# Layer 2 message product moved from seven fp32 block products to a three-product float32r split, with new staging of the squared adjacency and the transposed mask

A Trainium2 kernel in Tile, reviewed for correctness before it was run.

## The reference

~~~python
import numpy as np
import jax
import jax.numpy as jnp
def _softmax(x, axis=-1):
    return jax.nn.softmax(x, axis=axis)
def _gelu(x):
    return jax.nn.gelu(x, approximate=True)
def _silu(x):
    return jax.nn.silu(x)
def _sigmoid(x):
    return jax.nn.sigmoid(x)
def _layernorm(x, axis=-1, eps=1e-5):
    m = jnp.mean(x, axis=axis, keepdims=True)
    v = jnp.var(x, axis=axis, keepdims=True)
    return (x - m) / jnp.sqrt(v + eps)
def _scatter_add(tgt, idx, src, axis=0):
    return tgt.at[idx].add(src)
def _segment_sum(src, seg, n):
    return jax.ops.segment_sum(src, seg, n)
kernel_name = 'mk_adj_preln_d4_adj_128_4bd874'
def setup_inputs(seed: int = 0):
    np.random.seed(seed)
    _w = jnp.asarray
    def _rec_inputs():
        import jax
        import jax.numpy as jnp
        _gk = jax.random.key(seed)
        x = -0.000125 + 0.9999 * jax.random.normal(jax.random.fold_in(_gk, 1), (32, 512, 128), jnp.float32)
        _a = jax.random.bernoulli(jax.random.fold_in(_gk, 2), 0.0625, (512, 512))
        _a = jnp.logical_or(_a, jnp.swapaxes(_a, -1, -2))
        _a = jnp.logical_or(_a, jnp.eye(512, dtype=bool))
        _af = _a.astype(jnp.float32)
        _af = _af * jax.random.uniform(jax.random.fold_in(_gk, 3), (512, 512), jnp.float32, 0.05, 0.999837)
        adj = _af
        return x, adj
    x, adj = _rec_inputs()
    def _L0_gnn_setup():
        import jax, jax.numpy as jnp
        import numpy as np
        NEG = -9000000000000000.0
        key = jax.random.key(seed)
        k1, k2, k3, k4 = jax.random.split(key, 4)
        B, N, F_in, F_out, MAX_E = (16384, 16, 128, 128, 256)
        inp = jax.random.normal(k1, (B, N, F_in), dtype=jnp.float32)
        adj = jax.random.uniform(k2, (N, N), dtype=jnp.float32)
        limit = 1.414 * np.sqrt(6.0 / (F_in + F_out))
        W = jax.random.uniform(k3, (2, F_in, F_out), dtype=jnp.float32, minval=-limit, maxval=limit)
        e = jnp.ones((1, MAX_E), dtype=jnp.float32)
        stdv = 1.0 / np.sqrt(F_out)
        bias = jax.random.uniform(k4, (F_out,), dtype=jnp.float32, minval=-stdv, maxval=stdv)
        return {'input': inp, 'adj': adj, 'W': W, 'e': e, 'bias': bias}
    _L0_gnn_all = _L0_gnn_setup()
    _L0_gnn_in = {k: v for k, v in _L0_gnn_all.items() if k in ('W', 'e', 'bias', )}
    del _L0_gnn_all
    def _L1_gnn_setup():
        import jax, jax.numpy as jnp
        import numpy as np
        B, N, F_IN, F_OUT, ORDERS = (32, 2048, 128, 128, 2)
        NUM_MATRICES = 2 * ORDERS + 1
        def _cheb_hops(x0, A, orders):
            hops = []
            x1 = jnp.einsum('bnf,nw->bwf', x0, A)
            hops.append(x1)
            xk_1, xk_2 = (x1, x0)
            for _ in range(2, orders + 1):
                x2 = 2.0 * jnp.einsum('bnf,nw->bwf', xk_1, A) - xk_2
                hops.append(x2)
                xk_1, xk_2 = (x2, xk_1)
            return hops
        key = jax.random.key(seed)
        k1, k2, k3, k4, k5 = jax.random.split(key, 5)
        X = jax.random.normal(k1, (B, N, F_IN), dtype=jnp.float32)
        A1 = jax.random.uniform(k2, (N, N), dtype=jnp.float32) * (2.0 / N)
        A2 = jax.random.uniform(k3, (N, N), dtype=jnp.float32) * (2.0 / N)
        stdv = 1.0 / np.sqrt(F_OUT)
        Theta1 = jax.random.uniform(k4, (F_IN * NUM_MATRICES, F_OUT), dtype=jnp.float32, minval=-stdv, maxval=stdv)
        bias = jax.random.uniform(k5, (F_OUT,), dtype=jnp.float32, minval=-stdv, maxval=stdv)
        return {'X': X, 'A1': A1, 'A2': A2, 'Theta1': Theta1, 'bias': bias}
    _L1_gnn_all = _L1_gnn_setup()
    _L1_gnn_in = {k: v for k, v in _L1_gnn_all.items() if k in ('Theta1', 'bias', )}
    del _L1_gnn_all
    def _L2_gnn_setup():
        import jax, jax.numpy as jnp
        import numpy as np
        N, D, B = (8192, 128, 2)
        key = jax.random.key(seed)
        ks = jax.random.split(key, 9)
        H = jax.random.normal(ks[0], (B, N, D), dtype=jnp.float32)
        A = jax.random.uniform(ks[1], (N, N), dtype=jnp.float32)
        coeff = jax.random.uniform(ks[2], (N, N), dtype=jnp.float32) / N
        s_d = 1.0 / np.sqrt(D)
        s_2d = 1.0 / np.sqrt(2 * D)
        psi_w = jax.random.normal(ks[3], (D, D), dtype=jnp.float32) * s_d
        psi_b = jnp.zeros((D,), dtype=jnp.float32)
        phi1_w = jax.random.normal(ks[4], (2 * D, D), dtype=jnp.float32) * s_2d
        phi1_b = jnp.zeros((D,), dtype=jnp.float32)
        phi2_w = jax.random.normal(ks[5], (D, D), dtype=jnp.float32) * s_d
        phi2_b = jnp.zeros((D,), dtype=jnp.float32)
        return {'H': H, 'A': A, 'coeff': coeff, 'psi_w': psi_w, 'psi_b': psi_b, 'phi1_w': phi1_w, 'phi1_b': phi1_b, 'phi2_w': phi2_w, 'phi2_b': phi2_b}
    _L2_gnn_all = _L2_gnn_setup()
    _L2_gnn_in = {k: v for k, v in _L2_gnn_all.items() if k in ('psi_w', 'psi_b', 'phi1_w', 'phi1_b', 'phi2_w', 'phi2_b', )}
    del _L2_gnn_all
    def _L3_gnn_setup():
        import jax, jax.numpy as jnp
        import numpy as np
        B, N, D = (4, 8192, 128)
        key = jax.random.key(seed)
        kx, ka, kq, kk, kv = jax.random.split(key, 5)
        x = jax.random.normal(kx, (B, N, D), dtype=jnp.float32)
        mask = (jax.random.uniform(ka, (N, N)) < 0.05).astype(jnp.float32)
        A_shape = jnp.clip(mask + jnp.eye(N, dtype=jnp.float32), 0.0, 1.0)
        q = jax.random.normal(kq, (D, D), dtype=jnp.float32)
        k = jax.random.normal(kk, (D, D), dtype=jnp.float32)
        v = jax.random.normal(kv, (D, D), dtype=jnp.float32)
        return {'x': x, 'A_shape': A_shape, 'q': q, 'k': k, 'v': v}
    _L3_gnn_all = _L3_gnn_setup()
    _L3_gnn_in = {k: v for k, v in _L3_gnn_all.items() if k in ('q', 'k', 'v', )}
    del _L3_gnn_all
    return {
        "x": x,
        "adj": adj,
        "L0_gnn_W": _L0_gnn_in["W"],
        "L0_gnn_e": _L0_gnn_in["e"],
        "L0_gnn_bias": _L0_gnn_in["bias"],
        "L1_gnn_Theta1": _L1_gnn_in["Theta1"],
        "L1_gnn_bias": _L1_gnn_in["bias"],
        "L2_gnn_psi_w": _L2_gnn_in["psi_w"],
        "L2_gnn_psi_b": _L2_gnn_in["psi_b"],
        "L2_gnn_phi1_w": _L2_gnn_in["phi1_w"],
        "L2_gnn_phi1_b": _L2_gnn_in["phi1_b"],
        "L2_gnn_phi2_w": _L2_gnn_in["phi2_w"],
        "L2_gnn_phi2_b": _L2_gnn_in["phi2_b"],
        "L3_gnn_q": _L3_gnn_in["q"],
        "L3_gnn_k": _L3_gnn_in["k"],
        "L3_gnn_v": _L3_gnn_in["v"],
    }
def reference(x, adj, L0_gnn_W, L0_gnn_e, L0_gnn_bias, L1_gnn_Theta1, L1_gnn_bias, L2_gnn_psi_w, L2_gnn_psi_b, L2_gnn_phi1_w, L2_gnn_phi1_b, L2_gnn_phi2_w, L2_gnn_phi2_b, L3_gnn_q, L3_gnn_k, L3_gnn_v):
    import jax
    import jax.numpy as jnp
    def _L0_gnn_ref(input, adj, W, e, bias):
        import jax, jax.numpy as jnp
        import numpy as np
        NEG = -9000000000000000.0
        h0 = jnp.einsum('bnf,fg->bng', input, W[0])
        h1 = jnp.einsum('bnf,fg->bng', input, W[1])
        m = adj > 0
        idx = jnp.cumsum(m.reshape(-1).astype(jnp.int32)) - 1
        vals = e[0][idx].reshape(adj.shape)
        A = jnp.where(m, vals, jnp.float32(NEG))
        A = jax.nn.softmax(A, axis=1)
        M = jnp.eye(adj.shape[0], dtype=A.dtype)
        out = jnp.einsum('ij,bjg->big', A * M, h0) + jnp.einsum('ij,bjg->big', A * (1.0 - M), h1)
        return out + bias[None, None, :]
    def _L1_gnn_ref(X, A1, A2, Theta1, bias):
        import jax, jax.numpy as jnp
        import numpy as np
        B, N, F_IN, F_OUT, ORDERS = (32, 2048, 128, 128, 2)
        NUM_MATRICES = 2 * ORDERS + 1
        def _cheb_hops(x0, A, orders):
            hops = []
            x1 = jnp.einsum('bnf,nw->bwf', x0, A)
            hops.append(x1)
            xk_1, xk_2 = (x1, x0)
            for _ in range(2, orders + 1):
                x2 = 2.0 * jnp.einsum('bnf,nw->bwf', xk_1, A) - xk_2
                hops.append(x2)
                xk_1, xk_2 = (x2, xk_1)
            return hops
        xs = [X] + _cheb_hops(X, A1, ORDERS) + _cheb_hops(X, A2, ORDERS)
        x = jnp.stack(xs, axis=2)
        b, n = (X.shape[0], X.shape[1])
        x = x.reshape(b, n, -1)
        out = jax.nn.relu(x @ Theta1 + bias)
        return out
    def _L2_gnn_ref(H, A, coeff, psi_w, psi_b, phi1_w, phi1_b, phi2_w, phi2_b):
        import jax, jax.numpy as jnp
        import numpy as np
        N, D, B = (8192, 128, 2)
        weights = coeff * A
        features = jax.nn.relu(jnp.einsum('bnd,de->bne', H, psi_w) + psi_b)
        messages = jnp.einsum('nm,bnd->bmd', weights, features)
        phi_in = jnp.concatenate((messages, H), axis=-1)
        h = jax.nn.relu(jnp.einsum('bnk,kd->bnd', phi_in, phi1_w) + phi1_b)
        return jnp.einsum('bnd,de->bne', h, phi2_w) + phi2_b
    def _L3_gnn_ref(x, A_shape, q, k, v):
        import jax, jax.numpy as jnp
        import numpy as np
        B, N, D = (4, 8192, 128)
        input_dimension = x.shape[-1]
        Q = x @ q
        K = x @ k
        A = jnp.einsum('bnd,bmd->bnm', Q, K)
        A = A / jnp.sqrt(jnp.float32(input_dimension))
        A = jnp.tanh(A / 8.0) * 8.0
        A = jnp.exp(A) * A_shape
        A = A / jnp.sum(A, axis=-1, keepdims=True)
        out = A @ x @ v
        return out
    h = jnp.maximum(_layernorm(x, axis=-1), 0.0)
    x = x + _L0_gnn_ref(h, adj, L0_gnn_W, L0_gnn_e, L0_gnn_bias)
    h = jnp.maximum(_layernorm(x, axis=-1), 0.0)
    x = x + _L1_gnn_ref(h, adj, adj, L1_gnn_Theta1, L1_gnn_bias)
    h = jnp.maximum(_layernorm(x, axis=-1), 0.0)
    x = x + _L2_gnn_ref(h, adj, adj, L2_gnn_psi_w, L2_gnn_psi_b, L2_gnn_phi1_w, L2_gnn_phi1_b, L2_gnn_phi2_w, L2_gnn_phi2_b)
    h = jnp.maximum(_layernorm(x, axis=-1), 0.0)
    x = x + _L3_gnn_ref(h, adj, L3_gnn_q, L3_gnn_k, L3_gnn_v)
    return x
~~~

## The kernel before

This version passed the check below.

Parts that the change does not touch are left out, as marked.

~~~python
import math
from contextlib import ExitStack
import concourse.bass as bass
import concourse.tile as tile
from concourse import mybir
from concourse.masks import make_identity
from concourse._compat import with_exitstack
F32 = mybir.dt.float32
F16 = mybir.dt.float16
BF16 = mybir.dt.bfloat16
AF = mybir.ActivationFunctionType
OP = mybir.AluOpType
AX = mybir.AxisListType
P = 128
QR = 32
NQR = P // QR
NEG = 9000000000000000.0
EPS = 1e-5
@with_exitstack
def kernel_body(
    ctx: ExitStack,
    tc: tile.TileContext,
    x: bass.AP,
    adj: bass.AP,
    w_l0: bass.AP,
    e_l0: bass.AP,
    bias_l0: bass.AP,
    theta: bass.AP,
    bias_l1: bass.AP,
    psi_w: bass.AP,
    psi_b: bass.AP,
    phi1_w: bass.AP,
    phi1_b: bass.AP,
    phi2_w: bass.AP,
    phi2_b: bass.AP,
    q_w: bass.AP,
    k_w: bass.AP,
    v_w: bass.AP,
    out: bass.AP,
):
    nc = tc.nc
    B, N, D = x.shape
    NT = N // P
    NE = e_l0.shape[1]
    NK = NE // P
    NQ = B // 2
    const = ctx.enter_context(tc.tile_pool(name="const", bufs=1))
    xpool = ctx.enter_context(tc.tile_pool(name="xpool", bufs=NQ // 4))
    stats = ctx.enter_context(tc.tile_pool(name="stats", bufs=NQ + 2))
    psum = ctx.enter_context(tc.tile_pool(name="psum", bufs=8, space=bass.MemoryType.PSUM))
    work = ctx.enter_context(tc.tile_pool(name="work", bufs=4))
    bounce = ctx.enter_context(tc.tile_pool(name="bounce", bufs=4, space=bass.MemoryType.DRAM))
    def bank(name):
        return psum.tile([P, 512], F32, tag="bank", name=name)
# ... lines 55 to 58 left out
    def square_tile(name):
        return const.tile([P, NT, N], F32, tag="square", name=name, bufs=4)
    def crossed(ap):
        return ap.rearrange("p (a b c) -> p b a c", a=NT, b=NQR)
    def split(ap):
        return ap.rearrange("p (a b c) -> p a b c", a=NT, b=NQR)
    def load_crossed(dst, src):
        for b in range(NQR):
            tc.keep_in_program_order(
                nc.sync.dma_start(dst[:, b, :], src.rearrange("(a b c) w -> b a c w", a=NT, c=QR)[b]))
    adj_s = square_tile("adj_s")
    adj_r = adj.rearrange("(t p) j -> p t j", p=P)
    for t in range(NT):
        (nc.scalar if t % 2 else nc.sync).dma_start(adj_s[:, t, :], adj_r[:, t, :])
    xq, xt = [], []
    def x_tile(pool, bufs):
        x = pool.tile([P, 2, 2, NT, D], F32, tag="x", name=f"x_{len(xq)}", bufs=bufs)
        xq.append(x)
        xt.extend([x[:, 0], x[:, 1]])
    for _ in range(NQ // 4):
        x_tile(xpool, NQ // 4)
    def load_x(b):
        return nc.sync.dma_start(xt[b // 2][:, b % 2], x[b].rearrange("(t p) f -> p t f", p=P))
    def load_rows(ap, name):
        o = ap.shape[0] // P
        w = const.tile([P, o, ap.shape[1]], F32, name=name)
        nc.sync.dma_start(w, ap.rearrange("(o f) g -> f o g", f=P))
        return w
    def load_bcast(ap, name):
        w = const.tile([P, D], F32, name=name)
        nc.sync.dma_start(w, bass.AP(tensor=ap.tensor, offset=ap.offset, ap=[[0, P], [1, D]]))
        return w
    def spread(w, n):
# ... lines 92 to 96 left out
    ecol = const.tile([P, NK], F32, name="ecol")
    nc.sync.dma_start(ecol, e_l0.rearrange("o (k p) -> p (o k)", p=P))
    elast = const.tile([P, 1], F32, name="elast")
    nc.sync.dma_start(elast, bass.AP(tensor=e_l0.tensor, offset=e_l0.offset + NE - 1, ap=[[0, P], [1, 1]]))
    for b in range(2, 4):
        load_x(b)
    w0 = const.tile([P, 2, D], F32, name="w0")
    nc.sync.dma_start(w0, w_l0.rearrange("o f g -> f o g"))
    b0 = load_bcast(bias_l0, "b0")
    for b in range(4, B // 2):
# ... lines 107 to 112 left out
    phi1b = const.tile([P, 1], F32, name="phi1b")
    nc.sync.dma_start(phi1b, phi1_b.rearrange("(p o) -> p o", o=1))
    phi2 = load_rows(phi2_w, "phi2")[:, 0, :]
    phi2b = load_bcast(phi2_b, "phi2b")
    vw = load_rows(v_w, "vw")[:, 0, :]
    last = ctx.enter_context(tc.tile_pool(name="last", bufs=1))
    prep_scope = ExitStack()
    prep = prep_scope.enter_context(tc.tile_pool(name="prep", bufs=1))
    by_source = tc.manual_schedule(engines={mybir.EngineType.PE, mybir.EngineType.DVE,
                                            mybir.EngineType.Activation, mybir.EngineType.Pool})
    by_source.__enter__()
    cols = prep.tile([P, N], F16, name="cols")
    nc.gpsimd.iota(cols, pattern=[[1, N]], base=0, channel_multiplier=0,
                   allow_small_or_imprecise_dtypes=True)
    rows = prep.tile([P, NT], F32, name="rows")
    nc.gpsimd.iota(rows, pattern=[[P, NT]], base=0, channel_multiplier=1,
                   allow_small_or_imprecise_dtypes=True)
    ident = const.tile([P, P], F32, name="ident")
    make_identity(nc, ident)
    eps = const.tile([P, 1], F32, name="eps")
    nc.vector.memset(eps, EPS)
    nc.scalar.activation(prep.tile([P, 1], F32, name="powers"), eps, AF.Exp)
    minus_half = const.tile([P, NT, 2], F32, name="minus_half")
    nc.vector.memset(minus_half, -0.5)
    ones = const.tile([P, P], F32, name="ones")
    nc.vector.memset(ones, 1.0)
    known = prep.tile([P, NT, 2], F16, name="known")
    nc.vector.tensor_copy(known[:, :, 1], rows)
    upto = prep.tile([P, NT, N], F16, name="upto")
    for t in range(NT):
        nc.vector.tensor_scalar(upto[:, t, :], cols, rows[:, t : t + 1], None, OP.is_ge)
    shift, scale = {}, {}
    def ln_stats(q):
        for _ in stats_steps(q):
            pass
    def early_stats(q, whole):
        st = stats.tile([P, NT, 2, 3], F32, tag="bn", name=f"bn_{q}", bufs=4)
        sd = stats.tile([P, NT, 2], F32, tag="sd", name=f"sd_{q}", bufs=4)
        rs = stats.tile([P, NT, 2], F32, tag="rs", name=f"rs_{q}")
        sh = stats.tile([P, NT, 2], F32, tag="sh", name=f"sh_{q}")
        shift[q] = sh.rearrange("p k e -> p (k e)")
        scale[q] = rs.rearrange("p k e -> p (k e)")
        for b in range(2):
            for k in range(2 * b, 2 * b + 2):
                t = 2 * k % NT
                nc.vector.bn_stats(st[:, k].rearrange("p e s -> p (e s)"),
                                   xt[q][:, b, t : t + 2, :].rearrange("p t f -> p f t"))
            if whole and b == 0:
                yield
                continue
            half = slice(0 if whole else 2 * b, 2 * b + 2)
            nc.gpsimd.tensor_scalar(sd[:, half], st[:, half, :, 2], 1.0 / D, EPS, OP.mult, OP.add)
            nc.gpsimd.tensor_scalar(sh[:, half], st[:, half, :, 1], -1.0, None, OP.mult)
            nc.gpsimd.tensor_tensor(rs[:, half], sd[:, half], minus_half[:, half], OP.pow)
            nc.gpsimd.tensor_mul(sh[:, half], sh[:, half], rs[:, half])
            yield
    def stats_steps(q):
        st = stats.tile([P, NT, 2, 3], F32, tag="bn", name=f"bn_{q}", bufs=4)
# ... lines 171 to 175 left out
        sd = stats.tile([P, NT, 2], F32, tag="sd", name=f"sd_{q}", bufs=4)
        rs = stats.tile([P, NT, 2], F32, tag="rs", name=f"rs_{q}")
        sh = stats.tile([P, NT, 2], F32, tag="sh", name=f"sh_{q}")
        nc.scalar.activation(sd, st[:, :, :, 2], AF.Sqrt, bias=eps, scale=1.0 / D)
        yield
        nc.vector.reciprocal(rs, sd)
        nc.vector.scalar_tensor_tensor(sh, st[:, :, :, 1], -1.0, rs, OP.mult, OP.mult)
        shift[q] = sh.rearrange("p k e -> p (k e)")
        scale[q] = rs.rearrange("p k e -> p (k e)")
    def normed_tile(q):
        return work.tile([P, 2, NT, D], F32, tag="h", name=f"h_{q}", bufs=3)
    def normed_steps(q, h):
        for b in range(2):
            for t in range(NT):
                i = b * NT + t
                nc.scalar.activation(h[:, b, t, :], xt[q][:, b, t, :], AF.Relu,
                                     bias=shift[q][:, i : i + 1], scale=scale[q][:, i : i + 1])
                yield
    def normed(q):
        h = normed_tile(q)
        for _ in normed_steps(q, h):
            pass
        return h
    def feature_major(name):
        return work.tile([P, NQR, 2, P], F32, tag="hT", name=name, bufs=4)
    def pe_steps(h, name, hT, copy=nc.scalar.copy):
        ps = [bank(f"p_{name}_{b}") for b in range(2)]
        for b in range(2):
            for t in range(NT):
                nc.tensor.transpose(ps[b][:, blk(t)], h[:, b, t, :], ident)
        yield
        for b, p in enumerate(ps):
            (copy[b] if isinstance(copy, tuple) else copy)(
                hT[:, :, b, :].rearrange("p b (a c) -> p b a c", c=QR), crossed(p))
            yield
    def transposed(h, name):
        done = {}
        for _ in turn_steps(h, name, done):
            pass
        return done[name]
    def turn_steps(h, name, done):
        hb = late.tile([P, NQR, 2, NT, QR], F32, tag="hb", name=f"hb_{name}", bufs=2)
        for b in range(2):
            nc.vector.transpose(hb[:, :, b].rearrange("p j t r -> p t j r"),
                                h[:, b].rearrange("p t (j c) -> p t j c", c=QR))
            yield
        d = bounce.tile([NQR, QR, NQR, 2 * P], F32, tag="d", name=f"d_{name}")
        hT = feature_major(name)
        held = tc.keep_in_program_order if name.startswith("hT0") else lambda step: step
        for i in range(NQR):
            held(nc.sync.dma_start(d[:, :, i, :].rearrange("j c e -> c j e"),
                                   hb[i * QR : (i + 1) * QR].rearrange("c j b t r -> c j (b t r)")))
        held(nc.sync.dma_start(hT.rearrange("p i b n -> p (i b n)"), d.rearrange("j c i e -> (j c) (i e)")))
        done[name] = hT
    H = N // 2
    sums = {}
    def sum_steps(mat, name, eng=nc.gpsimd):
        a11, a12 = mat[:, 0:2, 0:H], mat[:, 2:4, 0:H]
        a21, a22 = mat[:, 0:2, H:N], mat[:, 2:4, H:N]
        extra = const.tile([P, 3, 2, H], F32, tag="sums", name=f"sums_{name}", bufs=2)
        s1, s2, s4 = extra[:, 0], extra[:, 1], extra[:, 2]
        sums[name] = {1: a11, 2: a12, 3: s4, 4: a22, 5: s1, 6: s2, 7: a21}
        for out, op, p, q in ((s1, OP.add, a21, a22), (s2, OP.subtract, s1, a11),
                              (a21, OP.subtract, a11, a21), (s4, OP.subtract, a12, s2)):
            tc.keep_in_program_order(eng.tensor_tensor(out, p, q, op))
            yield
    def att_copies(*which):
        for j, half, copy in which:
            copy(attT[:, j, half * H : half * H + H], pt[j][:, half * H : half * H + H])
    def att_sums():
        a11, a12 = attT[:, 0:2, 0:H], attT[:, 2:4, 0:H]
        a21, a22 = attT[:, 0:2, H:N], attT[:, 2:4, H:N]
        extra = const.tile([P, 3, 2, H], F32, tag="sums", name="sums_att", bufs=2)
        s1, s2, s4 = extra[:, 0], extra[:, 1], extra[:, 2]
        sums["att"] = {1: a11, 2: a12, 3: s4, 4: a22, 5: s1, 6: s2, 7: a21}
        yield
        for out, p, bank_of, half, first in ((s1, a21, 2, 1, False), (s2, s1, 0, 0, False),
                                             (a21, a21, 0, 0, True), (s4, s2, 2, 0, True)):
            for k in range(2):
                b = pt[bank_of + k][:, half * H : half * H + H]
                if out is s1:
                    nc.vector.tensor_add(out[:, k], b, p[:, k])
                elif first:
                    nc.vector.tensor_sub(out[:, k], b, p[:, k])
                else:
                    nc.vector.tensor_sub(out[:, k], p[:, k], b)
            yield
    def right_blocks(half, name, engs):
        right = {}
        for _ in right_steps(half, name, engs, right):
            pass
        return right
    def right_steps(half, name, engs, right):
        b11, b12, b21, b22 = half(0, 0), half(0, 1), half(1, 0), half(1, 1)
        if len(b11.shape) == 4:
            t = [work.tile([P, 2, 2, D], F32, tag="rt", name=f"rt_{name}_{i}", bufs=6) for i in range(4)]
        else:
            t = []
            for i in range(2):
                two = work.tile([P, 2, 2, D], F32, tag="rt", name=f"rt_{name}_{i}", bufs=6)
                t += [two[:, 0], two[:, 1]]
        right.update({1: b11, 2: b21, 3: b22, 4: t[3], 5: t[0], 6: t[1], 7: t[2]})
        for i, (p, q) in enumerate(((b12, b11), (b22, t[0]), (b22, b12), (b21, t[1]))):
            engs[i].tensor_sub(t[i], p, q)
            yield
    ORDER = ((1, "a", True), (6, "c", True), (5, "d", True), (7, "c", False), (2, "a", False),
             (4, "c", False), (3, "d", False))
    ORDER0 = (ORDER[0], ORDER[4]) + ORDER[1:4] + ORDER[5:]
    def products(name, form, left, right, evict, order=ORDER, on=lambda k, p: p):
        banks = {}
        for k, g, first in order:
            if first:
                banks[g] = bank(f"p_{name}_{g}")
            form(on(k, banks[g]), left[k], right[k], first)
            evict(k, banks[g])
            yield
    def by_feature(p, a, b, first):
        for k in range(2):
            nc.tensor.matmul(p[:, :H], b[:, k, :], a[:, k, :], start=(first and k == 0),
                             stop=(k == 1), skip_group_check=True)
    def by_token(p, a, b, first):
        for i in range(2):
            for k in range(2):
                nc.tensor.matmul(p[:, i * 2 * D : (i + 1) * 2 * D], a[:, k, blk(i)], b[:, k],
                                 start=(first and i == 0 and k == 0), stop=(k == 1),
                                 skip_group_check=True)
    def u_tile(name):
        return work.tile([P, 2, H], F32, tag="u", name=f"u_{name}", bufs=3)
    def mixed(name, left, right, dst):
        m1 = dst[:, 0, H:], dst[:, 1, :H], dst[:, 1, H:]
        def evict(k, p):
            p = p[:, :H]
            if k == 1:
                nc.scalar.copy(m1[0], p)
            elif k == 6:
                nc.vector.tensor_add(m1[1], p, m1[0])
            elif k == 7:
                nc.vector.tensor_add(m1[2], p, m1[0])
            elif k == 5:
                return
            elif k == 2:
                nc.scalar.copy(dst[:, 0, :H], p)
            elif k == 4:
                nc.vector.tensor_add(dst[:, 0, H:], p, m1[0])
            elif k == 3:
                nc.vector.tensor_add(dst[:, 1, :H], p, m1[1])
        def evict2(k, p):
            evict(k, p)
            if k == 5:
                held.append(p)
            if k == 7:
                nc.vector.tensor_add(dst[:, 1, H:], held[0][:, :H], m1[2])
        held = []
        return products(name, by_feature, left, right, evict2)
    def at(hT, b):
        return lambda t: hT[:, t, b, :]
    def columns(xT):
        return lambda t: xT[:, blk(t)]
    def projected(name, *terms):
        p = bank(name)
        for t in range(NT):
            for i, (hT, w) in enumerate(terms):
                nc.tensor.matmul(p[:, blk(t)], hT(t), w, start=(i == 0),
                                 stop=(i == len(terms) - 1))
        return tiles(p)
    def quad_tile(name):
        return work.tile([P, 2, 2 * N + 2 * NT], F32, tag="quad", name=name, bufs=2)
    def bias(r):
        x11 = xq[r][:, :, 0, 0:2, :]
        nc.gpsimd.tensor_add(x11, x11, b0[:, None, None, :].to_broadcast([P, 2, 2, D]))
    g, rights = {}, {}
    def project_steps(q, hT, copy=nc.scalar.copy):
        r, w = divmod(q, 2)
        if w == 0:
            if r % 3 == 2:
                g[r] = square_tile(f"g_{r}").rearrange("p t (b w f) -> p t b w f", b=2, w=2)
            else:
                t = quad_tile(f"g_{r}").rearrange("p w e -> p (w e)")[:, : 4 * N]
# ... lines 354 to 359 left out
    def right_of(r):
        rights[r] = {}
        return right_steps(lambda J, b: g[r][:, 2 * J : 2 * J + 2, b], f"g_{r}", [nc.gpsimd] * 4, rights[r])
    def go(steps, n=99):
        for _ in range(n):
            if next(steps, steps) is steps:
                return
    def transpose_rows(banks, src, t):
        for j in range(NT):
            nc.tensor.transpose(banks[j][:, blk(t)], src[:, t, blk(j)], ident)
    adjT_d = bounce.tile([N, N], F32, tag="adjT", name="adjT_d", bufs=1)
    def turn_adj():
        ab = last.tile([P, N // QR, NT, QR], F32, tag="x", name="adj_squares")
        for t in range(NT):
            nc.vector.transpose(ab[:, :, t, :], adj_s[:, t, :].rearrange("p (j c) -> p j c", c=QR))
            yield
        for b in range(NQR):
            tc.keep_in_program_order(
                nc.sync.dma_start(adjT_d[:, blk(b)].rearrange("(j r) e -> r j e", r=QR),
                                  ab[b * QR : (b + 1) * QR].rearrange("r j t c -> r j (t c)")))
        yield
    def keep_busy(n):
        p = bank("p_idle")
        for _ in range(n):
            nc.tensor.matmul(p, upto[:, 0, blk(0)], upto[:, 0, :], start=True, stop=True)
    m = prep.tile([P, NT, N], F16, name="m")
    rc = prep.tile([P, NT], F32, name="rc")
    att = square_tile("att")
    ident16 = prep.tile([P, P], F16, name="ident16")
    nc.gpsimd.tensor_copy(ident16, ident)
    keep_busy(12)
    for t in range(NT):
        nc.vector.tensor_scalar(m[:, t, :], adj_s[:, t, :], 0.0, None, OP.is_gt, OP.add,
                                accum_out=rc[:, t : t + 1])
        nc.gpsimd.tensor_scalar(att[:, t, :], m[:, t, :], -1.0, -NEG, OP.add, OP.mult)
    rch = prep.tile([P, NT], F16, name="rch")
    nc.vector.tensor_copy(rch, rc)
    pi = bank("p_incl")
    for t in range(NT):
        for s in range(t + 1):
            nc.tensor.matmul(pi[:, t : t + 1], upto[:, s, blk(t)], rch[:, s : s + 1],
                             start=(s == 0), stop=(s == t))
    p = bank("p_qk_t")
    nc.tensor.transpose(p[:, blk(0)], qw, ident)
    nc.tensor.transpose(p[:, blk(1)], kw, ident)
    qkT = prep.tile([P, 2, D], F32, name="qkT")
    nc.scalar.copy(qkT, tiles(p)[:, :2, :])
    scores = {}
    for t in range(NT):
        scores[t] = bank(f"p_later_{t}")
        nc.tensor.matmul(scores[t], ident16, m[:, t, :], start=True, stop=False)
    p_qk = bank("p_qk")
    nc.tensor.matmul(p_qk[:, :D], qkT[:, 0, :], qkT[:, 1, :], start=True, stop=True)
    qk = const.tile([P, D], F32, name="qk")
    nc.scalar.copy(qk, p_qk[:, :D])
# ... lines 415 to 417 left out
    incl = prep.tile([P, NT], F32, name="incl")
    nc.vector.tensor_copy(incl, pi[:, :NT])
    before = prep.tile([P, NT], F32, name="before")
    nc.vector.tensor_sub(before, incl, rc)
    nc.vector.tensor_scalar(known[:, :, 0], before, float(NE), None, OP.min)
    next(early[0])
    elastn = prep.tile([P, 1], F32, name="elastn")
    nc.gpsimd.tensor_scalar(elastn, elast, -1.0, None, OP.mult)
    ecoln = prep.tile([P, NK], F32, name="ecoln")
    nc.gpsimd.tensor_scalar(ecoln, ecol, -1.0, None, OP.mult)
    parts = []
    for i in range(3):
        eh = prep.tile([P, NK], BF16, name=f"eh_{i}")
        nc.gpsimd.tensor_copy(eh, ecoln)
        part = prep.tile([P, NK], F32, name=f"part_{i}")
        nc.gpsimd.tensor_copy(part, eh)
        if i < 2:
            nc.gpsimd.tensor_sub(ecoln, ecoln, part)
        parts.append(part)
    h = {q: normed_tile(q) for q in range(3)}
    hT = {q: feature_major(f"hT0_{q}") for q in range(4)}
    normal = [normed_steps(q, h[q]) for q in range(3)]
    go(normal[0])
    of_row = prep.tile([P, NT, NE], F16, name="of_row")
    pg = [bank(f"p_row_{i}").rearrange("p (j k) -> p j k", j=2) for i in range(NT // 2)]
    for t in range(NT):
        s = prep.tile([P, NE], F16, tag="lt", name=f"lt_{t}", bufs=2)
        nc.vector.tensor_scalar(s, cols[:, :NE], incl[:, t : t + 1], None, OP.is_lt)
        nc.vector.scalar_tensor_tensor(of_row[:, t, :], cols[:, :NE], before[:, t : t + 1], s,
                                       OP.is_ge, OP.mult)
        for j in range(NT):
            nc.tensor.matmul(pg[j // 2][:, j % 2, :], m[:, t, blk(j)], of_row[:, t, :],
                             start=(t == 0 and j % 2 == 0), stop=(t == NT - 1), skip_group_check=True)
    pb = bank("p_known")[:, : 2 * NK].rearrange("p (k e) -> p k e", e=2)
    for kk in range(NK):
        for t in range(NT):
            nc.tensor.matmul(pb[:, kk, :], of_row[:, t, blk(kk)], known[:, t, :],
                             start=(t == 0), stop=(t == NT - 1))
    next(early[1])
    pgs = prep.tile([P, NT, NE], F16, name="pgs")
    nc.scalar.copy(pgs[:, 0:2, :], pg[0])
    nc.vector.tensor_copy(pgs[:, 2:4, :], pg[1])
    row_of = prep.tile([P, NK], F32, name="row_of")
    nc.vector.tensor_copy(row_of, pb[:, :, 1])
    rest = prep.tile([P, NK], F32, name="rest")
    nc.vector.tensor_sub(rest, rows[:, :NK], pb[:, :, 0])
    def turn_first(b):
        p = bank(f"p_hT0_0_{b}")
        for t in range(NT):
            nc.tensor.transpose(p[:, blk(t)], h[0][:, b, t, :], ident)
        nc.scalar.copy(hT[0][:, :, b, :].rearrange("p b (a c) -> p b a c", c=QR), crossed(p))
    turn_first(0)
    pw = [bank(f"p_upto_{kk}") for kk in range(NK)]
    for kk in range(NK):
        for j in range(NT):
            nc.tensor.matmul(pw[kk][:, j * P :], pgs[:, j, blk(kk)], upto[:, j, j * P :],
                             start=(j == 0), stop=(j == NT - 1), skip_group_check=True)
    copies = [nc.scalar.copy, (nc.scalar.copy, nc.vector.tensor_copy), nc.scalar.copy]
# ... lines 476 to 478 left out
    col_of = prep.tile([P, NK], F32, name="col_of")
    at_row = prep.tile([P, NK, N], BF16, name="at_row")
    at_col = prep.tile([P, NK, N], BF16, name="at_col")
    at_part = prep.tile([P, 3, NK, N], BF16, name="at_part")
    us = [prep.tile([P, N], F32, tag="u", name=f"u_{t}", bufs=NT) for t in range(NT)]
    next(early[1])
    for kk in range(NK):
        s = prep.tile([P, N], F16, tag="scr", name=f"scr_c{kk}", bufs=2)
        nc.vector.tensor_scalar(s, pw[kk], rest[:, kk : kk + 1], None, OP.is_le, OP.add,
                                accum_out=col_of[:, kk : kk + 1])
    for kk in range(NK):
# ... lines 490 to 497 left out
    diag = prep.tile([P, NT, P], F32, name="diag")
    least = prep.tile([P, NT], F32, name="least")
    total = prep.tile([P, NT], F32, name="total")
# ... lines 501 to 566 left out
    late = ctx.enter_context(tc.tile_pool(name="late", bufs=4))
    for _ in range(NQ // 4, NQ // 2 - 1):
        x_tile(late, NQ // 4 - 1)
    def straight(hT, b, scale, name):
        s = late.tile([P, N], F32, tag="hs", name=name, bufs=6)
# ... lines 572 to 610 left out
    def halves(p):
        return p.rearrange("p (i e) -> p i e", i=2)
    def straight_block(p, src, I, weight, first):
        for i in range(2):
            for w in range(2):
                nc.tensor.matmul(p[:, (2 * i + w) * D : (2 * i + w + 1) * D], src(w)[:, blk(2 * I + i)], weight,
                                 start=(first and i == 0 and w == 0), stop=True, skip_group_check=True)
    def round0(r):
        now = rights.pop(r)
        if r == 0:
            adiag.append(work.tile([P, N], F32, tag="rt", name="adiag", bufs=6))
            p_adiag = bank("p_adiag")
        A, C = 2 * r, 2 * r + 1
# ... lines 624 to 659 left out
        for i, _ in enumerate(products(f"l0_{r}", by_token, sums["att"], now, evict,
# ... lines 661 to 750 left out
            elif i == 6:
                go(stats_c)
        p = bank(f"p_l0_{r}_e")
        diagonal(p, 1, 1, True)
        nc.vector.tensor_add(x_of(1, 1), of_pairs(halves(p)), x_of(1, 1))
# ... lines 756 to 766 left out
    def layer1(r):
        A, C = 2 * r, 2 * r + 1
        h, hT, right, hs = {}, {}, {}, {}
        def turned(q):
            hT[q] = transposed(h[q], f"hT1_{q}")
            right[q] = right_blocks(lambda J, b: h[q][:, b, 2 * J : 2 * J + 2, :], f"h_{q}", [nc.gpsimd] * 4)
        def x1T(q):
            if not x1:
                x1.append(square_tile("x1T").rearrange("p (w b) e -> p w b e", w=2))
            return x1[0][:, q % 2]
        def first(q):
            for _ in mixed(f"x1T_{q}", sums["adj"], right[q], x1T(q)):
                pass
            for b in range(2):
                hs[q, b] = straight(hT[q], b, None, f"hs_{q}_{b}")
        def weighed(q):
            for b in range(2):
                p = projected(f"p_w_{q}_{b}", (columns(hs[q, b]), th[:, 1, :]), (columns(x1T(q)[:, b]), th[:, 2, :]))
                nc.scalar.copy(w1[:, :, b, q % 2, :], p)
        h[A] = normed(A)
# ... lines 787 to 798 left out
        def operands():
            weighed(C)
            return right_blocks(lambda J, b: w1[:, 2 * J : 2 * J + 2, b], f"w_{r}",
                                [nc.vector] + [nc.gpsimd] * 3)
        sooner = r == 0 or C == NQ - 1
# ... lines 804 to 810 left out
        def own(p, I, b, first):
            straight_block(p, lambda w: hs[A + w, b], I, th[:, 0, :], first)
        def each(y):
            return y.rearrange("p w (i f) -> p w i f", i=2)
        def finish(y, I, b):
            x = x_block(r, I, b).rearrange("p w i f -> p w (i f)")
            nc.vector.scalar_tensor_tensor(x, y, 0.0, x, OP.max, OP.add)
        def done(p, y, I, b):
            nc.vector.tensor_add(each(y), of_pairs(halves(p)), each(y))
            finish(y, I, b)
        def evict(k, p):
            pv = of_pairs(halves(p))
            if k == 1:
                nc.vector.tensor_add(each(u[0]), pv, b1[:, None, None, :].to_broadcast([P, 2, 2, D]))
                for I, name in ((0, "b"), (1, "e")):
                    held[name] = bank(f"p_l1_{r}_{name}")
                    own(held[name], I, I, True)
            elif k == 6:
# ... lines 829 to 834 left out
            elif k == 2:
                y = work.tile([P, 2, H], F32, tag="rt", name=f"y1_{r}", bufs=6)
# ... lines 837 to 845 left out
        def on(k, p):
            return held["b"] if k == 2 else p
        for _ in products(f"l1_{r}", by_token, sums["adj"], right2, evict, on=on):
            pass
        if C < NQ - 1:
            ln_stats(A)
            ln_stats(C)
    def layer1_stats():
        ln_stats(NQ - 2)
        yield
        ln_stats(NQ - 1)
    msgs, values = [], {}
    def values_tile(q, b):
        r = q + 2 * b
        if r not in values:
            values[r] = quad_tile(f"qkh_hv_{r}")
        return values[r][:, b]
    def layer2(q):
        h = normed(q)
        yield
        hT = transposed(h, f"hT2_{q}")
        yield
        yield
        feat = []
        for b in range(2):
            pf = projected(f"p_feat_{q}_{b}", (at(hT, b), psi))
            feat.append(late.tile([P, NT, D], F32, tag="hs", name=f"feat_{q}_{b}", bufs=6))
            nc.vector.tensor_add(feat[b], pf, spread(psib, NT))
            nc.scalar.activation(feat[b], feat[b], AF.Relu)
        right = right_blocks(lambda J, b: feat[b][:, 2 * J : 2 * J + 2, :], f"feat_{q}", [nc.gpsimd] * 4)
        yield
        if q % 2 == 0:
            msgs.append(quad_tile(f"msgT_{q}"))
        msgT = msgs[-1][:, q % 2, : 2 * N].rearrange("p (b w) -> p b w", b=2)
        for _ in mixed(f"msgT_{q}", sums["sq"], right, msgT):
            pass
        for b in range(2):
            for i in range(0, NT, 2):
                xi = xt[q][:, b, i : i + 2, :]
                tc.keep_in_program_order(nc.gpsimd.tensor_add(xi, xi, spread(phi2b, 2)))
        yield
        h1T = msgT
        for b in range(2):
            ph = bank(f"p_phi1_{q}_{b}")
            nc.tensor.matmul(ph, phi1[:, 1, :], hT[:, :, b, :], start=True, stop=False)
            nc.tensor.matmul(ph, phi1[:, 0, :], msgT[:, b], start=False, stop=True)
            nc.scalar.activation(crossed(h1T[:, b]), split(ph), AF.Relu, bias=phi1b)
        yield
        for b in range(2):
            po = projected(f"p_l2_{q}_{b}", (columns(h1T[:, b]), phi2))
            nc.vector.tensor_add(xt[q][:, b], po, xt[q][:, b])
        ln_stats(q)
    def layer3(q):
        h = normed(q)
        yield
        hT = transposed(h, f"hT3_{q}")
        yield
        yield
        for b in range(2):
            pp = bank(f"p_qkh_{q}_{b}")
            nc.tensor.matmul(pp, qk, hT[:, :, b, :], start=True, stop=True)
            both = values_tile(q, b)
            qkh = both[:, :N]
            nc.vector.tensor_copy(crossed(qkh), split(pp))
            pv = projected(f"p_hv_{q}_{b}", (at(hT, b), vw))
            hv = both[:, N : N + NT * (D + 1)].rearrange("p (t f) -> p t f", f=D + 1)
            nc.vector.memset(hv[:, :, D : D + 1], 1.0)
            nc.vector.tensor_copy(hv[:, :, :D], pv)
            yield
            ex = square_tile(f"ex_{q}_{b}")
            for t in range(NT):
                ps = bank(f"p_score_{q}_{b}_{t}")
                nc.tensor.matmul(ps, hT[:, t, b, :], qkh, start=True, stop=True)
                nc.scalar.activation(ex[:, t, :], ps, AF.Tanh, scale=1.0 / (8.0 * math.sqrt(D)))
            for t in range(NT):
                nc.scalar.activation(ex[:, t, :], ex[:, t, :], AF.Exp, scale=8.0)
                eng = nc.gpsimd if t % 2 and q + b > 0 else nc.vector
                eng.tensor_mul(split(ex[:, t, :]), split(ex[:, t, :]), crossed(adjTx[0][:, t, :]))
            yield
            out_r = out[2 * q + b].rearrange("(t p) f -> p t f", p=P)
            rsum = stats.tile([P, NT], F32, tag="rsum", name=f"rsum_{q}_{b}", bufs=4)
            final = b == 1 and q == NQ - 1
            n = 1 if final else 2
            for i0 in range(0, NT, n):
                po = bank(f"p_av_{q}_{b}_{i0}").rearrange("p (i f) -> p i f", i=2)[:, :n]
                for i in range(n):
                    for t in range(NT):
                        nc.tensor.matmul(po[:, i, : D + 1], ex[:, t, blk(i0 + i)], hv[:, t, :],
                                         start=(t == 0), stop=(t == NT - 1))
                nc.vector.reciprocal(rsum[:, i0 : i0 + n], po[:, :, D])
                for i in range(n):
                    xi = xt[q][:, b, i0 + i, :]
                    nc.vector.scalar_tensor_tensor(xi, po[:, i, :D], rsum[:, i0 + i : i0 + i + 1], xi,
                                                   OP.mult, OP.add)
                if final:
                    nc.sync.dma_start(out_r[:, i0, :], xt[q][:, b, i0, :])
            if not final:
                nc.sync.dma_start(out_r, xt[q][:, b])
    adjTx = []
    def square():
        sq = square_tile("sq")
        load_crossed(sq, adj)
        adjTx.append(square_tile("adjTx"))
        load_crossed(adjTx[0], adjT_d)
        yield
        for i in range(NT):
            s = late.tile([P, N], F32, tag="hs", name=f"sq_{i}", bufs=6)
            nc.gpsimd.tensor_mul(split(s), crossed(sq[:, i, :]), crossed(sq[:, i, :]))
            nc.gpsimd.tensor_copy(sq[:, i, :], s)
        yield from sum_steps(sq, "sq")
    next_layer = layer1(0)
    for r in range(NQ // 2):
        if r == NQ // 2 - 1:
            next(next_layer)
        round0(r)
    by_source.__exit__(None, None, None)
    waiting = [[next_layer, layer1(1), layer0_stats()]]
    for r in range(2, NQ // 2):
        waiting += [[], [layer1(r)]]
    waiting[5].append(square())
    waiting[-1].append(layer2(0))
    waiting += [[layer2(q)] for q in range(1, NQ)]
    waiting[-NQ + 7].append(layer1_stats())
    waiting += [[layer3(q)] for q in range(NQ)]
    active = []
    while waiting or active:
        if waiting:
            active += waiting.pop(0)
        if not waiting and len(active) == 2:
            active.reverse()
        active = [g for g in active if next(g, active) is not active]
_INS = [
    "x", "adj", "L0_gnn_W", "L0_gnn_e", "L0_gnn_bias", "L1_gnn_Theta1", "L1_gnn_bias",
    "L2_gnn_psi_w", "L2_gnn_psi_b", "L2_gnn_phi1_w", "L2_gnn_phi1_b", "L2_gnn_phi2_w",
    "L2_gnn_phi2_b", "L3_gnn_q", "L3_gnn_k", "L3_gnn_v",
]
_OUTS = [((32, 512, 128), "float32")]
def kernel(**inputs):
    import numpy as _np
    import concourse.bacc as _bacc
    import concourse.tile as _tile
    from concourse import mybir as _mybir
    from concourse.bass_utils import run_bass_kernel_spmd as _run
    nc = _bacc.Bacc("TRN2", target_bir_lowering=False, num_devices=1)
    arrays, args = {}, []
    for name in _INS:
        a = _np.ascontiguousarray(inputs[name])
        arrays[f"in_{name}_dram"] = a
        args.append(nc.dram_tensor(f"in_{name}_dram", a.shape, _mybir.dt.from_np(a.dtype), kind="ExternalInput").ap())
    for i, (shape, dtype) in enumerate(_OUTS):
        dt = _mybir.dt.from_np(_np.dtype(dtype))
        args.append(nc.dram_tensor(f"out_{i}_dram", shape, dt, kind="ExternalOutput").ap())
    with _tile.TileContext(nc) as tc:
# ... lines 999 to 1003 left out
~~~

## The change

The change replaces the seven-product fp32 block scheme of layer 2's messages with three full float32r products over a high, a low and a combined part of each operand. The scale factors `DOWN`, `LOW` and `UP` are chosen so that `near * UP + far` gives back the whole product. The squared adjacency is now loaded and split one row block at a time while layer 1 runs. Its third part sits in an enlarged `sums` slot, and the transposed mask is loaded later because the high and low parts take two `square` slots.

~~~diff
--- before.py
+++ after.py
@@ -5,8 +5,9 @@
 from concourse import mybir
 from concourse.masks import make_identity
 from concourse._compat import with_exitstack
 F32 = mybir.dt.float32
+F32R = mybir.dt.float32r
 F16 = mybir.dt.float16
 BF16 = mybir.dt.bfloat16
 AF = mybir.ActivationFunctionType
 OP = mybir.AluOpType
@@ -15,8 +16,11 @@
 QR = 32
 NQR = P // QR
 NEG = 9000000000000000.0
 EPS = 1e-5
+LOW = 4096.0
+DOWN = 1.0 - 1.0 / 8192.0
+UP = 1.0 + 1.0 / 4096.0
 @with_exitstack
 def kernel_body(
     ctx: ExitStack,
     tc: tile.TileContext,
@@ -231,9 +235,9 @@
     sums = {}
     def sum_steps(mat, name, eng=nc.gpsimd):
         a11, a12 = mat[:, 0:2, 0:H], mat[:, 2:4, 0:H]
         a21, a22 = mat[:, 0:2, H:N], mat[:, 2:4, H:N]
-        extra = const.tile([P, 3, 2, H], F32, tag="sums", name=f"sums_{name}", bufs=2)
+        extra = const.tile([P, 4, 2, H], F32, tag="sums", name=f"sums_{name}", bufs=2)
         s1, s2, s4 = extra[:, 0], extra[:, 1], extra[:, 2]
         sums[name] = {1: a11, 2: a12, 3: s4, 4: a22, 5: s1, 6: s2, 7: a21}
         for out, op, p, q in ((s1, OP.add, a21, a22), (s2, OP.subtract, s1, a11),
                               (a21, OP.subtract, a11, a21), (s4, OP.subtract, a12, s2)):
@@ -244,9 +248,9 @@
             copy(attT[:, j, half * H : half * H + H], pt[j][:, half * H : half * H + H])
     def att_sums():
         a11, a12 = attT[:, 0:2, 0:H], attT[:, 2:4, 0:H]
         a21, a22 = attT[:, 0:2, H:N], attT[:, 2:4, H:N]
-        extra = const.tile([P, 3, 2, H], F32, tag="sums", name="sums_att", bufs=2)
+        extra = const.tile([P, 4, 2, H], F32, tag="sums", name="sums_att", bufs=2)
         s1, s2, s4 = extra[:, 0], extra[:, 1], extra[:, 2]
         sums["att"] = {1: a11, 2: a12, 3: s4, 4: a22, 5: s1, 6: s2, 7: a21}
         yield
         for out, p, bank_of, half, first in ((s1, a21, 2, 1, False), (s2, s1, 0, 0, False),
@@ -326,8 +330,33 @@
             if k == 7:
                 nc.vector.tensor_add(dst[:, 1, H:], held[0][:, :H], m1[2])
         held = []
         return products(name, by_feature, left, right, evict2)
+    def left_parts(src, parts, i):
+        high, low, mid = (part[:, i, :] for part in parts)
+        nc.scalar.activation(high, src, AF.Copy, scale=DOWN)
+        yield
+        nc.gpsimd.tensor_sub(src, src, high.bitcast(F32))
+        nc.scalar.activation(low, src, AF.Copy, scale=LOW)
+        yield
+        nc.gpsimd.tensor_sub(mid, low.bitcast(F32), high.bitcast(F32))
+        yield
+    def right_parts(src, name):
+        high, low, mid = (work.tile([P, NT, D], F32R, tag="rt", name=f"{part}_{name}", bufs=6)
+                          for part in ("high", "low", "mid"))
+        nc.scalar.activation(high, src, AF.Copy, scale=DOWN)
+        nc.gpsimd.tensor_sub(low, src, high.bitcast(F32))
+        nc.vector.scalar_tensor_tensor(mid, high.bitcast(F32), UP, src, OP.mult, OP.subtract)
+        return high, low, mid
+    def mixed_parts(name, left, right, dst):
+        near, far = bank(f"p_{name}_near"), bank(f"p_{name}_far")
+        for p, part in ((near, 0), (near, 1), (far, 2)):
+            for t in range(NT):
+                nc.tensor.matmul(p, right[part][:, t, :], left[part][:, t, :],
+                                 start=(t == 0 and part != 1), stop=(t == NT - 1 and part != 0))
+            if part == 1:
+                nc.scalar.activation(dst, near, AF.Copy, scale=UP)
+        nc.vector.tensor_add(dst, far, dst)
     def at(hT, b):
         return lambda t: hT[:, t, b, :]
     def columns(xT):
         return lambda t: xT[:, blk(t)]
@@ -871,15 +900,15 @@
             pf = projected(f"p_feat_{q}_{b}", (at(hT, b), psi))
             feat.append(late.tile([P, NT, D], F32, tag="hs", name=f"feat_{q}_{b}", bufs=6))
             nc.vector.tensor_add(feat[b], pf, spread(psib, NT))
             nc.scalar.activation(feat[b], feat[b], AF.Relu)
-        right = right_blocks(lambda J, b: feat[b][:, 2 * J : 2 * J + 2, :], f"feat_{q}", [nc.gpsimd] * 4)
+        right = [right_parts(feat[b], f"feat_{q}_{b}") for b in range(2)]
         yield
         if q % 2 == 0:
             msgs.append(quad_tile(f"msgT_{q}"))
         msgT = msgs[-1][:, q % 2, : 2 * N].rearrange("p (b w) -> p b w", b=2)
-        for _ in mixed(f"msgT_{q}", sums["sq"], right, msgT):
-            pass
+        for b in range(2):
+            mixed_parts(f"msgT_{q}_{b}", sq, right[b], msgT[:, b])
         for b in range(2):
             for i in range(0, NT, 2):
                 xi = xt[q][:, b, i : i + 2, :]
                 tc.keep_in_program_order(nc.gpsimd.tensor_add(xi, xi, spread(phi2b, 2)))
@@ -940,20 +969,24 @@
                 if final:
                     nc.sync.dma_start(out_r[:, i0, :], xt[q][:, b, i0, :])
             if not final:
                 nc.sync.dma_start(out_r, xt[q][:, b])
-    adjTx = []
+    adjTx, sq = [], []
     def square():
-        sq = square_tile("sq")
-        load_crossed(sq, adj)
+        sq.extend(const.tile([P, NT, N], F32R, tag="square", name=f"sq_{part}", bufs=4) for part in ("high", "low"))
+        sq.append(const.tile([P, NT, N], F32R, tag="sums", name="sq_mid", bufs=2))
+        adj_b = adj.rearrange("(a b c) w -> b a c w", a=NT, c=QR)
+        for i in range(NT):
+            row = late.tile([P, N], F32, tag="hs", name=f"adj_{i}", bufs=6)
+            tc.keep_in_program_order(nc.sync.dma_start(row, adj_b[i]))
+            yield
+            s = late.tile([P, N], F32, tag="hs", name=f"sq_{i}", bufs=6)
+            nc.gpsimd.tensor_mul(split(s), crossed(row), crossed(row))
+            yield from left_parts(s, sq, i)
+    def load_mask():
+        yield
         adjTx.append(square_tile("adjTx"))
         load_crossed(adjTx[0], adjT_d)
-        yield
-        for i in range(NT):
-            s = late.tile([P, N], F32, tag="hs", name=f"sq_{i}", bufs=6)
-            nc.gpsimd.tensor_mul(split(s), crossed(sq[:, i, :]), crossed(sq[:, i, :]))
-            nc.gpsimd.tensor_copy(sq[:, i, :], s)
-        yield from sum_steps(sq, "sq")
     next_layer = layer1(0)
     for r in range(NQ // 2):
         if r == NQ // 2 - 1:
             next(next_layer)
@@ -961,12 +994,13 @@
     by_source.__exit__(None, None, None)
     waiting = [[next_layer, layer1(1), layer0_stats()]]
     for r in range(2, NQ // 2):
         waiting += [[], [layer1(r)]]
-    waiting[5].append(square())
+    waiting[2].append(square())
     waiting[-1].append(layer2(0))
     waiting += [[layer2(q)] for q in range(1, NQ)]
     waiting[-NQ + 7].append(layer1_stats())
+    waiting[-2].append(load_mask())
     waiting += [[layer3(q)] for q in range(NQ)]
     active = []
     while waiting or active:
         if waiting:
~~~

## The check

The check is the build for the chip, then a run in the instruction-level simulator with its race detector on. The run must end, and the outputs must be finite and agree with the reference within bounds. The ways it can end:

A. it passes
B. a data race: two accesses to the same memory (SBUF, PSUM or DRAM) that nothing orders, a PSUM bank conflict among them
C. a semaphore race: a wait that different increments can meet, or an increment or clear that is not ordered with a wait and can change what the wait sees
D. deadlock or hang: instructions wait on each other for ever, whether the build finds the cycle, the simulator stops, or the run times out
E. NaN or inf turns up in an output or on the way
F. wrong values: finite, but they differ from the reference by more than the check allows
G. a read of memory that was never written or still holds another tile's data, or an access out of bounds
H. the build refuses the kernel: no space, an operand or instruction that the hardware rules do not allow, or a check of the builder such as low-precision accumulation
I. the chip stops the program with an error

## The review, before the run

**Algebra.** Let d = L − hL, so low_L = 4096d and mid_L = 4096d − hL. On the right, low_R = R − hR and mid_R = hR/4096 − low_R. Then `near * UP` = hR·hL + hR·hL/4096 + 4096·low_R·d + low_R·d. Adding `far` cancels the /4096 and ×4096 terms and leaves (hR + low_R)(hL + d) = R·L. The split is sound up to float32r rounding of the parts.

**Layout.** `adj_b[i]` is the same rearrangement that `load_crossed` used, and `split(s)` with `crossed(row)` is unchanged. `mixed_parts` sums feat[n,f]·sq[n,w] over the four t blocks into [D, N], as `mixed` did. Safe.

**PSUM.** `near` is opened by part 0 with t=0 and closed by part 1 with t=3. `far` has its own group and its own bank. Each output is 512 fp32, exactly one bank. The ACT read of `near` and the DVE read of `far` follow tracked dependencies. Safe.

**`square` slots (4).** During the later layer 1 work the holders are `adj_s`, `x1T`, `sq_high` and `sq_low`. `adjTx` comes at iteration 27, and one slot is left for `ex` until layer 2 ends. That is slower but has no cycle.

**`sums` slots (2).** `sq_mid` follows `sums_att`, which ends with layer 0. Its 2048 elements match the enlarged [4, 2, 256]. Safe as an allocation.

**`rt` slots (6).** `right_parts` needs 3 × 2 = 6 per q. In program order `mixed_parts` of q precedes `right_parts` of q+1. No cycle found.

**SBUF.** The change adds 4 KiB per partition. A rough tally of the visible pools is about 205 to 208 KiB, and the SBUF page of the Trainium skill gives about 208 usable. This is tight and cannot be closed from the excerpt.

**Order of writing and reading the split adjacency.** This place deserves the least trust. The driver loop advances every active generator once per iteration, so program order can be counted.

`waiting` has 1 + 2·6 = 13 entries before the layer 2 entries are added. `waiting[2].append(square())` starts `square` at iteration 2. `waiting[-1].append(layer2(0))` starts `layer2(0)` at iteration 12.

`square` yields once after each `dma_start(row, ...)` and three times in `left_parts`, so each block costs four iterations:
- i=0: row 2, high 3, low 4, mid 5
- i=1: 6, 7, 8, 9
- i=2: 10, 11, 12, 13
- i=3: row 14, high 15, low 16, **mid 17**

`layer2(0)` runs `normed` at 12, `transposed` at 13, nothing at 14 (two adjacent yields), `feat` and `right_parts` at 15, and **`mixed_parts` at 16**.

At iteration 16 `square` runs first and writes `low` for block 3, so the high and low parts are complete. `mid` for block 3 is traced one iteration later. The matmul with `part` 2 and t=3 therefore reads `sq[2][:, 3, :]` before its only writer exists in program order. Tile derives a RAW edge only from an earlier write. It will instead make the later `tensor_sub(mid, ...)` wait for this reader, as a WAR, so scheduling cannot repair the order and the race detector has nothing unordered to report.

The bytes in question are elements 1536 to 2047 of the `sums` slot. `sums_att` occupied that slot but wrote only `extra[:, 0]` to `extra[:, 2]`. The fourth quarter was added by this change and no tile has written it. The simulator holds NaN there or refuses the read. If the run continues, `far` and then `msgT` become NaN for both batches of q=0.

The old version started at entry 5 and issued its last `sum_steps` write at iteration 9, so it had ample margin.

**Others.** Float32r operands are produced by rounding writes, and fp32 reads of them go through `bitcast`. `adjTx` is filled at iteration 27, before any `layer3` starts. Hidden `layer1` yields could affect `hs` slots, but no cycle shows.

Chances: A 4%, B 1%, C 0%, D 2%, E 20%, F 3%, G 62%, H 8%, I 0%.

Forecast: G.

## The result

The version read memory that it had not written, or went out of bounds.

~~~text
RuntimeError: Attempt to read data for sbuf tensor sq_mid_2228 (id: 385) accessed memory that's uninitialized
~~~

## The repair

A later version passed the same check. Against the failing version:

~~~diff
--- before.py
+++ after.py
@@ -328,24 +328,21 @@
             if k == 5:
                 held.append(p)
             if k == 7:
                 nc.vector.tensor_add(dst[:, 1, H:], held[0][:, :H], m1[2])
         held = []
         return products(name, by_feature, left, right, evict2)
     def left_parts(src, parts, i):
         high, low, mid = (part[:, i, :] for part in parts)
         nc.scalar.activation(high, src, AF.Copy, scale=DOWN)
-        yield
         nc.gpsimd.tensor_sub(src, src, high.bitcast(F32))
         nc.scalar.activation(low, src, AF.Copy, scale=LOW)
-        yield
         nc.gpsimd.tensor_sub(mid, low.bitcast(F32), high.bitcast(F32))
-        yield
     def right_parts(src, name):
         high, low, mid = (work.tile([P, NT, D], F32R, tag="rt", name=f"{part}_{name}", bufs=6)
                           for part in ("high", "low", "mid"))
         nc.scalar.activation(high, src, AF.Copy, scale=DOWN)
         nc.gpsimd.tensor_sub(low, src, high.bitcast(F32))
         nc.vector.scalar_tensor_tensor(mid, high.bitcast(F32), UP, src, OP.mult, OP.subtract)
         return high, low, mid
     def mixed_parts(name, left, right, dst):
         near, far = bank(f"p_{name}_near"), bank(f"p_{name}_far")
@@ -975,33 +972,34 @@
         sq.extend(const.tile([P, NT, N], F32R, tag="square", name=f"sq_{part}", bufs=4) for part in ("high", "low"))
         sq.append(const.tile([P, NT, N], F32R, tag="sums", name="sq_mid", bufs=2))
         adj_b = adj.rearrange("(a b c) w -> b a c w", a=NT, c=QR)
         for i in range(NT):
             row = late.tile([P, N], F32, tag="hs", name=f"adj_{i}", bufs=6)
             tc.keep_in_program_order(nc.sync.dma_start(row, adj_b[i]))
             yield
             s = late.tile([P, N], F32, tag="hs", name=f"sq_{i}", bufs=6)
             nc.gpsimd.tensor_mul(split(s), crossed(row), crossed(row))
-            yield from left_parts(s, sq, i)
+            left_parts(s, sq, i)
+            yield
     def load_mask():
         yield
         adjTx.append(square_tile("adjTx"))
         load_crossed(adjTx[0], adjT_d)
     next_layer = layer1(0)
     for r in range(NQ // 2):
         if r == NQ // 2 - 1:
             next(next_layer)
         round0(r)
     by_source.__exit__(None, None, None)
     waiting = [[next_layer, layer1(1), layer0_stats()]]
     for r in range(2, NQ // 2):
         waiting += [[], [layer1(r)]]
-    waiting[2].append(square())
+    waiting[5].append(square())
     waiting[-1].append(layer2(0))
     waiting += [[layer2(q)] for q in range(1, NQ)]
     waiting[-NQ + 7].append(layer1_stats())
     waiting[-2].append(load_mask())
     waiting += [[layer3(q)] for q in range(NQ)]
     active = []
     while waiting or active:
         if waiting:
             active += waiting.pop(0)
~~~

## Which parts matter

Each of these was run through the same check:

- only the part of the repair at lines 984 to 984 (from `yield from left_parts(s, sq, i)`) of the failing version: was refused by the build ("  line 1033, in kernel: with _tile.TileContext(nc) as tc:")
- only the part of the repair at lines 998 to 998 (from `waiting[2].append(square())`) of the failing version: read memory that it had not written, or went out of bounds ("RuntimeError: Attempt to read data for sbuf tensor sq_high_2629 (id: 434) accessed memory that's potentially conflicting with /   - g_5_1437 (line 64, id: 259)")
- the repair without its part at lines 337 to 342 (from `yield`) of the failing version: was refused by the build ("  line 1033, in kernel: with _tile.TileContext(nc) as tc:")
- the repair without its part at lines 998 to 998 (from `waiting[2].append(square())`) of the failing version: passed the check

## Why

**Cause.** `square` and `layer2(0)` are generators that the driver steps once each per iteration, and nothing else fixes the order in which their instructions are traced. The changed `square` needs four iterations per row block: one `yield` after `dma_start(row, adj_b[i])` and three inside `left_parts`. It starts at `waiting[2].append(square())`.

**Count.** NQ is 16, so `waiting` has 1 + 2·6 = 13 entries when `waiting[-1].append(layer2(0))` runs, and `layer2(0)` starts at iteration 12. `square` starts at iteration 2, and its block i=3 falls as follows:
- row at 14
- high at 15
- low at 16
- mid at 17

`layer2(0)` reaches `mixed_parts` at iteration 16, after its yields at 12, 13, 14 and 15. In iteration 16 `square` is stepped first, because it joined `active` earlier. High and low are then complete for all four blocks, but mid lacks block 3.

The `far` matmul of part 2 with t=3 is therefore traced before `nc.gpsimd.tensor_sub(mid, ...)` for that block. A read-after-write edge can only point to an earlier write, so nothing makes the matmul wait.

The missing block is elements 1536 to 2047 of `sq_mid`. That is the quarter this change added to the `sums` slot. The earlier holders of the tag write only `extra[:, 0]` to `extra[:, 2]`. Hence the tool reports `sq_mid` as "uninitialized" and names no other tile.

For q=1, `mixed_parts` falls at iteration 17, after `square` has written that block. Only q=0 is affected.

**What removes it.** Two edits act together. The three `yield`s leave `left_parts`, and `yield from left_parts(s, sq, i)` becomes a plain call followed by one `yield`. Each block then takes two iterations. From a start at 2 the last parts are traced at 9. From a start at 5 they are traced at 12. Both come before 16. This is a cure: every writer now precedes its reader in program order, so the dependency is recorded.

Neither edit stands alone. Without the `yield`s, `left_parts` returns None and `yield from left_parts(s, sq, i)` would raise in Python; that form was not run. If `left_parts` keeps its `yield`s, a plain call only creates a generator and writes nothing. Both runs of that shape were refused by the build. The text shown gives no reason for the refusal; tiles with no writer would fit it.

**What has no part in it.** Moving the start from `waiting[2]` to `waiting[5]` is not needed: the repair without it passed. Alone it makes matters worse. Block 3 would have its row at 17 and high at 18, so the first unwritten read is `sq_high` block 3. The run of that part names `sq_high`, in memory that had belonged to `g_5`, one of the `square` tiles. That agrees with the count.

Starting at `waiting[1]` and keeping the old `left_parts` would put mid block 3 at iteration 16, just before the reader. This is not run, and its effect on the `square` slots is unchecked.

**Not settled.** The message names neither the reading instruction nor the block; both come from the count. Why the repair also delays the start is not shown.

## On a chip

Harm is to be expected on a chip. By the code, the matmul does not wait for the later write of `mid`, so it would take whatever bytes the SBUF slot holds. Unless those bytes happened to be the right values, the messages of q=0 would be wrong, and nothing in the code would flag it. What those bytes would be is not shown, and no chip run is shown.

## The review in hindsight

The review was right, and the deciding step was counting both generators iteration by iteration: "low 16, **mid 17**" against "**`mixed_parts` at 16**". It then worked out that the missing block lies in the quarter of the slot that `sums_att` never wrote, which predicts the tool's word "uninitialized" for `sq_mid`.

It left open whether the simulator would refuse the read or carry NaN onward, and gave E 20% for that. The rule that never-written memory is NaN would have allowed either, and the run shows a refusal.

Its doubt over SBUF space ("tight and cannot be closed from the excerpt") is closed by the runs: this version reached the simulator, and the repaired one passed with the same tile sizes.

## What to carry to other kernels

When work is interleaved by stepping generators, a `yield` is part of the dependency order. After adding yields or moving a start, count the iteration of the last write and of the first read for every shared tile. A framework that derives edges from program order cannot repair a reader traced before its writer. Moving the producer's start without recounting can change which tile is caught instead of curing the fault, as the run with `waiting[5]` alone shows. When a generator becomes a plain function, change its body and its call together.
